# Linear attention and a top-two mixture of experts over 16 images

A Trainium2 kernel in raw Bass, and a series of changes to it. Each change is traced through the code, then its result is given.

The kernel takes 16 images of 128 channels by 1024 tokens through normalized linear attention, a residual, a second normalization, a top-two gate over 8 experts, and the expert layers. Each call of `body(b, a1, a2)` runs 32 slots in which up to three images are in flight: `b` in its experts, `a2` in its output projection and gate, `a1` in its attention front. SP moves data to and from DRAM, PE does matmuls and transposes, ACT and DVE read PSUM, and Pool does SBUF arithmetic such as the high and low splits and the sums into `x1_ch`. The two PSUM banks of `ab` are shared by the uses in `BANK_USES`: `claim` waits for the `READ_OUT` count of the previous use of the same bank. Other order between engines comes from counting semaphores, mostly awaited at image index times a per-image count, with a start `CREDIT` on `s_added` and `s_weighted`.

## The inputs

The reference program's inputs, by name, type and shape:

~~~text
x: float32 [16, 128, 32, 32]
L0_conv_W_qkv: float32 [384, 128]
L0_conv_W_out: float32 [128, 128]
L0_conv_b_out: float32 [128]
L0_conv_g_norm: float32 [128]
L0_conv_g_out: float32 [128]
L0_ffn_gate_w: float32 [128, 8]
L0_ffn_gate_b: float32 [8]
L0_ffn_W1: float32 [8, 128, 256]
L0_ffn_b1: float32 [8, 256]
L0_ffn_W2: float32 [8, 256, 128]
L0_ffn_b2: float32 [8, 128]
~~~

## The kernel

This version passes the check below. Parts that the changes do not touch are left out, as marked.

~~~python
from contextlib import ExitStack
import concourse.bass as bass
from concourse import mybir
ALU = mybir.AluOpType
ACT = mybir.ActivationFunctionType
X_AXIS = mybir.AxisListType.X
F32 = mybir.dt.float32
F32R = mybir.dt.float32r
P = 128
BATCH, CH, TOK = 16, 128, 1024
TILES = TOK // P
HALF = TOK // 2
HT = HALF // P
HEADS, HEAD_DIM = 4, 32
EXPERTS, HIDDEN = 8, 256
KT = HIDDEN // P
SLOTS = 2 * EXPERTS * KT
UNITS = 2 * EXPERTS
AHEAD = 3
HB = 4
LN_C_EPS, LN_T_EPS, RMS_EPS = 1e-6, 1e-5, 1e-12
BANK_USES = [("F0", 0, 2), ("F1", 1, 2), ("X0", 0, 1), ("X1", 1, 1), ("O0", 0, 2), ("O1", 1, 2),
             ("G0", 0, 2), ("G1", 1, 2), ("Q0", 0, 1), ("Q1", 1, 1), ("Q2", 0, 1), ("Q3", 1, 1),
             ("Q4", 0, 1), ("Q5", 1, 1), ("Q6", 0, 1), ("Q7", 1, 1), ("L", 0, 2), ("KT", 1, 1),
             ("KB", 0, 1), ("CW", 1, 2), ("C", 0, 1), ("T0", 1, 1), ("M", 0, 1), ("T1", 1, 1)]
BANK_OF = {name: bank for name, bank, _ in BANK_USES}
class Image:
    def __init__(self, pair, parity):
        self.pair, self.parity = pair, parity
        self.index = pair * 2 + parity
    def plus(self, n):
        return Image(self.pair + (self.parity + n) // 2, (self.parity + n) % 2)
def wait(eng, sem, value):
    if not isinstance(value, int) or value > 0:
        eng.wait_ge(sem, value)
def build(nc, x, w_qkv, w_out, b_out, g_norm, g_out, gate_w, gate_b, w1, b1, w2, b2, out):
# ... lines 37 to 40 left out
    scratch = nc.dram_tensor("routing_scratch", [2 * EXPERTS * TILES, P], F32, kind="Internal").ap()
    with ExitStack() as ctx:
        def sb(name, shape, dt=F32):
            return ctx.enter_context(nc.sbuf_tensor(name, shape, dt))
        def sem(name):
            return ctx.enter_context(nc.semaphore(name))
        hidden_ps = ctx.enter_context(nc.psum_tensor("hidden_ps", [P, HB, HALF], F32))
        y_ps = ctx.enter_context(nc.psum_tensor("y_ps", [P, 2, HALF], F32))
        ab = ctx.enter_context(nc.psum_tensor("ab", [P, 2, HALF], F32))
# ... lines 50 to 137 left out
        s_xf_split = sem("xf_split")
        s_lg_mm, s_gate, s_gate_exp = sem("logits"), sem("gate_step"), sem("gate_exp")
        s_cw_mm, s_cw_rows, s_scratch = sem("cw_transposed"), sem("cw_rows_done"), sem("cw_in_dram")
        s_cw_in = [[sem(f"cw_in{h}{q}") for q in range(2)] for h in range(2)]
        s_up, s_gelu, s_hi, s_lo = sem("up_done"), sem("gelu_done"), sem("high_done"), sem("low_done")
        s_down, s_weighted, s_added = sem("down_done"), sem("weighted_done"), sem("added_done")
        s_out = [[sem(f"stored{p}{h}") for h in range(2)] for p in range(2)]
        ST1, ST2, GATE = 5, 7, 19
        WREADY = 7
        POOL_CONSTS = 4 + EXPERTS
        CREDIT = 1
        READ_OUT = {"F0": (s_y, 2, 1), "F1": (s_y, 2, 2), "X0": (s_x_tok, 2, 1), "X1": (s_x_tok, 2, 2),
                    "O0": (s_x1_ch, 2, 1), "O1": (s_x1_ch, 2, 2), "G0": (s_xf_ch, 2, 1), "G1": (s_xf_ch, 2, 2),
                    "L": (s_gate, GATE, 1), "KT": (s_k_max, 2, 1), "KB": (s_k_sub, 1, 1), "CW": (s_cw_rows, 1, 1),
                    "C": (s_ctx, 2, 2), "T0": (s_q_ch, 2, 1), "M": (s_mix, 1, 1), "T1": (s_q_ch, 2, 2)}
        READ_OUT.update({f"Q{t}": (s_qkv, TILES, t + 1) for t in range(TILES)})
        def last_read_of(name, a1, a2):
            order = [n for n, bank, _ in BANK_USES if bank == BANK_OF[name]]
            stage = {n: st for n, _, st in BANK_USES}
            image = {1: a1, 2: a2}
            for n in reversed(order[:order.index(name)]):
                if image[stage[n]] is not None:
                    s, per, k = READ_OUT[n]
                    return s, image[stage[n]].index * per + k
            s, per, k = READ_OUT[order[-1]]
            before = (a1.index if a1 is not None else BATCH) - 1
            return s, before * per + k
        def run(eng, body):
            body(None, Image(0, 0), None)
            body(None, Image(0, 1), Image(0, 0))
            with eng.Fori(0, BATCH // 2 - 1) as pair:
                for parity in range(2):
                    b = Image(pair, parity)
                    body(b, b.plus(2), b.plus(1))
            body(Image(BATCH // 2 - 1, 0), None, Image(BATCH // 2 - 1, 1))
            body(Image(BATCH // 2 - 1, 1), None, None)
        block = ctx.enter_context(nc.Block())
        @block.sync
        def _(sp):
            def load_x(a):
                wait(sp, s_x_split, (a.index - 1) * 2)
                wait(sp, s_x_tr, (a.index - 1) * 2)
                sp.dma_start(x_sb[:, a.parity, :], x_dram[bass.ds(a.index * P, P), :]).then_inc(s_x_in[a.parity], 16)
            sp.dma_start(wqkv_raw, w_qkv.rearrange("(j o) c -> o j c", j=3)).then_inc(s_load_qkv, 16)
            sp.dma_start(g_norm_bc[:, :], g_norm.partition_broadcast(P)).then_inc(s_load_qkv, 16)
            load_x(Image(0, 0))
            sp.dma_start(w1_raw.rearrange("p (e h) -> p e h", e=EXPERTS), w1_dram).then_inc(s_load_experts, 16)
            sp.dma_start(w2_raw.rearrange("p (e d) -> p e d", d=CH), w2_dram).then_inc(s_load_experts, 16)
            def body(b, a1, a2):
                if a1 is not None and not (b is None and a2 is None):
                    load_x(a1)
                if b is not None:
                    store(b, 0)
                if a2 is not None:
                    rows = EXPERTS * TILES
                    wait(sp, s_cw_rows, a2.index + 1)
                    sp.dma_start(scratch[a2.parity * rows:(a2.parity + 1) * rows, :], cw_rows[:, :]).then_inc(s_scratch, 16)
                    sp.wait_ge(s_scratch, (a2.index + 1) * 16)
                    for h in range(2):
                        if b is not None:
                            sp.wait_ge(s_weighted, b.index * UNITS + (h + 1) * EXPERTS + CREDIT)
                        elif h == 1:
                            sp.wait_ge(s_wsplit, 4)
                        for q in range(2):
                            half_rows = scratch[a2.parity * rows:(a2.parity + 1) * rows, :].rearrange(
                                "(e t) n -> e t n", e=EXPERTS)[q * 4:q * 4 + 4, h * HT:(h + 1) * HT, :]
                            sp.dma_start(cw[:, h, q * 4:q * 4 + 4, :],
                                         half_rows.rearrange("e t n -> e (t n)").partition_broadcast(P)
                                         ).then_inc(s_cw_in[h][q], 16)
                if b is not None:
                    store(b, 1)
            def store(b, h):
                sp.wait_ge(s_added, b.index * UNITS + (h + 1) * EXPERTS + CREDIT)
                sp.dma_start(out_dram[bass.ds(b.index * P, P), h * HALF:(h + 1) * HALF],
                             x1_ch[:, b.parity, h * HALF:(h + 1) * HALF]).then_inc(s_out[b.parity][h], 16)
            run(sp, body)
            for p in range(2):
                for h in range(2):
                    sp.wait_ge(s_out[p][h], 16 * (BATCH // 2))
        @block.gpsimd
        def _(pool):
            def turnstile():
                pool.tensor_tensor(turn_out[:, :], turn_in[:, :], turn_in[:, :], ALU.add)
            pool.memset(ident[:, :], 0.0).then_inc(s_ident, 1)
            pool.memset(ones[:, :], 1.0).then_inc(s_const, 1)
            pool.memset(minus_half[:, :], -0.5).then_inc(s_const, 1)
            pool.memset(rms_eps[:, :], RMS_EPS).then_inc(s_const, 1)
            pool.memset(turn_in[:, :], 0.0).then_inc(s_const, 1)
            pool.memset(weighted[:, 0, 0:1], 0.0).then_inc(s_added, CREDIT)
            for e in range(EXPERTS):
                pool.memset(rank[:, e:e + 1], float(EXPERTS - e)).then_inc(s_const, 1)
            pool.wait_ge(s_ident, 1)
            pool.affine_select(out=ident[:, :], in_=ident[:, :], compare_op=ALU.not_equal, fill=1.0,
                               base=0, pattern=[[-1, P]], channel_multiplier=1).then_inc(s_ident, 1)
            pool.wait_ge(s_const, POOL_CONSTS)
            def add(b, s):
                u = s // KT
                h = u // EXPERTS
                dst = x1_ch[:, b.parity, h * HALF:(h + 1) * HALF]
                if u % EXPERTS == 0:
                    pool.wait_ge(s_x1_ch, b.index * 2 + h + 1)
                else:
                    pool.wait_ge(s_added, b.index * UNITS + u + CREDIT)
                pool.wait_ge(s_weighted, b.index * UNITS + u + 1 + CREDIT)
                pool.tensor_tensor(dst, dst, weighted[:, u % 2, :], ALU.add).then_inc(s_added, 1)
            def body(b, a1, a2):
                for s in range(SLOTS):
                    if a2 is not None:
                        n = a2.index
                        if s == 3:
                            wait(pool, s_y, n * 2)
                            pool.wait_ge(s_ss, n * 2 + 2)
                            pool.tensor_tensor(ss[:, 1, :], ss[:, 0, :], rms_eps[:, :], ALU.add).then_inc(s_rms, 1)
                            pool.wait_ge(s_rms, n * 2 + 1)
                            pool.tensor_tensor(r_rms[:, :], ss[:, 1, :], minus_half[:, :], ALU.pow).then_inc(s_rms, 1)
                        if s == 7:
                            pool.wait_ge(s_y, n * 2 + 2)
                            pool.tensor_tensor(x1_tok[:, :, :], x_tok[:, a2.parity, :, :], x1_tok[:, :, :],
                                               ALU.add).then_inc(s_x1, 1)
                        if s == 10:
                            pool.wait_ge(s_st2, n * ST2 + ST2)
                            pool.tensor_tensor(r2[:, :], st2[:, 3, :], minus_half[:, :], ALU.pow).then_inc(s_r2, 1)
                        if s == 14:
                            pool.wait_ge(s_xf_ch, n * 2 + 2)
                            if b is not None:
                                pool.wait_ge(s_up, b.index * SLOTS)
                            turnstile()
                            pool.tensor_scalar(xfh[:, a2.parity, :], xf_ch[:, :], 1.0, None, ALU.mult).then_inc(s_xf_split, 1)
                        if s == 15:
                            pool.wait_ge(s_xf_split, n * 2 + 1)
                            pool.tensor_tensor(xfl[:, a2.parity, :], xf_ch[:, :],
                                               xfh[:, a2.parity, :].bitcast(F32), ALU.subtract).then_inc(s_xf_split, 1)
                    if a1 is not None:
                        n = a1.index
                        if s == 5:
                            pool.wait_ge(s_x_in[a1.parity], a1.pair * 16 + 16)
                            wait(pool, s_qkv_mm, n * TILES)
                            turnstile()
                            pool.tensor_scalar(xh[:, :], x_sb[:, a1.parity, :], 1.0, None, ALU.mult).then_inc(s_x_split, 1)
                        if s == 6:
                            pool.wait_ge(s_x_split, n * 2 + 1)
                            pool.tensor_tensor(xl[:, :], x_sb[:, a1.parity, :], xh[:, :].bitcast(F32),
                                               ALU.subtract).then_inc(s_x_split, 1)
                        if s == 12:
                            wait(pool, s_qkv, n * TILES)
                            pool.wait_ge(s_st1, n * ST1 + ST1)
                            pool.tensor_tensor(r1[:, :], st1[:, 4, :], minus_half[:, :], ALU.pow).then_inc(s_r1, 1)
                        if s == 20:
                            pool.wait_ge(s_q_max, n + 1)
                            q = qkv[:, :, 0:P].rearrange("p t (h d) -> p t h d", d=HEAD_DIM)
                            m = q_stat[:, 0, :].rearrange("p (t h) -> p t h", h=HEADS).unsqueeze(3).broadcast_to(
                                (P, TILES, HEADS, HEAD_DIM))
                            pool.tensor_tensor(q, q, m, ALU.subtract).then_inc(s_q_sub, 1)
                        if s == 25:
                            pool.wait_ge(s_q_sum, n * 2 + 2)
                            q = qkv[:, :, 0:P].rearrange("p t (h d) -> p t h d", d=HEAD_DIM)
                            m = q_stat[:, 2, :].rearrange("p (t h) -> p t h", h=HEADS).unsqueeze(3).broadcast_to(
                                (P, TILES, HEADS, HEAD_DIM))
                            pool.tensor_tensor(q, q, m, ALU.mult).then_inc(s_q_norm, 1)
                    if b is not None and s % KT == 1 and s > 1:
                        add(b, s - KT)
                if b is not None:
                    add(b, SLOTS - 1)
            run(pool, body)
        @block.scalar
        def _(act):
# ... lines 304 to 310 left out
            def gelu(b, s):
                act.wait_ge(s_up, b.index * SLOTS + s + 1)
                bank = hidden_ps[:, s % HB, :]
                act.activation(bank, bank, ACT.Gelu, bias=b1_t[:, s % UNITS:s % UNITS + 1]).then_inc(s_gelu, 1)
            def high(b, s):
                act.wait_ge(s_gelu, b.index * SLOTS + s + 1)
                act.activation(gh[:, s % HB, :], hidden_ps[:, s % HB, :], ACT.Copy).then_inc(s_hi, 1)
            def body(b, a1, a2):
                for s in range(SLOTS):
                    if a2 is not None:
                        n = a2.index
                        if s in (1, 2):
                            h = s - 1
                            act.wait_ge(s_fin, n * 2 + h + 1)
                            act.activation(square[:, h, :], ab[:, h, :], ACT.Square).then_inc(s_square, 1)
                        if s in (10, 11):
                            h = s - 10
                            if h == 0:
                                for k in range(2):
                                    wait(act, s_out[a2.parity][k], a2.pair * 16)
                            act.wait_ge(s_o_tr, n * 2 + h + 1)
                            act.activation(x1_ch[:, a2.parity, h * HALF:(h + 1) * HALF], ab[:, h, :],
                                           ACT.Copy).then_inc(s_x1_ch, 1)
                        if s in (13, 14):
                            h = s - 13
                            act.wait_ge(s_g_tr, n * 2 + h + 1)
                            if h == 0:
                                wait(act, s_xf_split, n * 2)
                                wait(act, s_lg_mm, n)
                            act.activation(xf_ch[:, h * HALF:(h + 1) * HALF], ab[:, h, :], ACT.Copy).then_inc(s_xf_ch, 1)
                        if s == 23:
                            act.wait_ge(s_gate, n * GATE + 3)
                            act.activation(gate[:, 1, :, :], gate[:, 0, :, :], ACT.Exp).then_inc(s_gate_exp, 1)
                        if s == 26:
                            wait(act, s_scratch, n * 16)
                            act.wait_ge(s_cw_mm, n + 1)
                            act.activation(cw_rows[:, :], ab[0:EXPERTS * TILES, BANK_OF["CW"], 0:P],
                                           ACT.Copy).then_inc(s_cw_rows, 1)
                    if a1 is not None:
                        n = a1.index
                        if s in (8, 9):
                            h = s - 8
                            if h == 0:
                                wait(act, s_x1, n - 1)
                            act.wait_ge(s_x_tr, n * 2 + h + 1)
                            act.activation(x_tok[:, a1.parity, h * HT:(h + 1) * HT, :].rearrange("p t c -> p (t c)"),
# ... lines 357 to 362 left out
                        if s in (28, 29):
                            h = s - 28
                            act.wait_ge(s_q_tr, n * 2 + h + 1)
                            if h == 0:
                                wait(act, s_fin, (n - 1) * 2)
                            act.activation(q_ch[:, a1.parity, h * HALF:(h + 1) * HALF], ab[:, BANK_OF[f"T{h}"], :],
                                           ACT.Copy).then_inc(s_q_ch, 1)
# ... lines 370 to 384 left out
                    high(a2, 1)
            run(act, body)
        @block.vector
        def _(dve):
            for i in range(HEADS):
                rows = slice(i * HEAD_DIM, (i + 1) * HEAD_DIM)
                for j in range(HEADS):
                    dve.memset(head_mask[rows, j * HEAD_DIM:(j + 1) * HEAD_DIM],
                               float(HEAD_DIM) ** -0.5 if i == j else 0.0)
            dve.memset(cw_tok[:, 1, :, :], 0.0)
            dve.memset(w_mean[:, 0:1], 0.0).then_inc(s_weighted, CREDIT)
            dve.wait_ge(s_weighted, CREDIT)
            dve.wait_ge(s_const, POOL_CONSTS)
            dve.wait_ge(s_ident, 2)
            dve.wait_ge(s_load_qkv, 32)
            dve.tensor_tensor(wqkv_c, wqkv_raw, g_norm_bc[:, :].unsqueeze(1).broadcast_to((P, 3, P)),
                              ALU.mult).then_inc(s_wqkv, 1)
            dve.wait_ge(s_wqkv, 1)
            dve.tensor_reduce(w_mean[:, :], wqkv_c, X_AXIS, ALU.add).then_inc(s_wqkv, 1)
            dve.wait_ge(s_wqkv, 2)
            dve.tensor_scalar(w_mean[:, :], w_mean[:, :], 1.0 / CH, None, ALU.mult).then_inc(s_wqkv, 1)
            dve.wait_ge(s_wqkv, 3)
            for j in range(3):
# ... lines 408 to 417 left out
            dve.tensor_copy(w_out_t[:, :], ab[:, 1, 0:P]).then_inc(s_wready, 1)
            dve.tensor_copy(b1_t[:, :], ab[:, 1, P:P + EXPERTS * KT]).then_inc(s_wready, 1)
            dve.tensor_copy(b2_t[:, :], ab[:, 1, P + 16:P + 16 + EXPERTS]).then_inc(s_wready, 1)
            def split_experts():
                dve.wait_ge(s_load_experts, 32)
                w1f, w2f = (w[:, :, :].rearrange("p e n -> p (e n)") for w in (w1h, w2h))
                dve.tensor_copy(w1f, w1_raw).then_inc(s_wsplit, 1)
                dve.tensor_copy(w2f, w2_raw).then_inc(s_wsplit, 1)
                dve.wait_ge(s_wsplit, 2)
                dve.tensor_tensor(w1l[:, :, :].rearrange("p e n -> p (e n)"), w1_raw, w1f.bitcast(F32),
                                  ALU.subtract).then_inc(s_wsplit, 1)
                dve.tensor_tensor(w2l[:, :, :].rearrange("p e n -> p (e n)"), w2_raw, w2f.bitcast(F32),
                                  ALU.subtract).then_inc(s_wsplit, 1)
            def low(b, s):
                dve.wait_ge(s_hi, b.index * SLOTS + s + 1)
                dve.tensor_tensor(gl[:, s % HB, :], hidden_ps[:, s % HB, :], gh[:, s % HB, :].bitcast(F32),
                                  ALU.subtract).then_inc(s_lo, 1)
            def weigh(b, s):
                u = s // KT
                h, e = u // EXPERTS, u % EXPERTS
                if e % 4 == 0:
                    dve.wait_ge(s_cw_in[h][e // 4], b.index * 16 + 16)
                dve.wait_ge(s_added, b.index * UNITS + u - 1 + CREDIT)
                dve.wait_ge(s_down, b.index * UNITS + u + 1)
                dve.scalar_tensor_tensor(out=weighted[:, u % 2, :], in0=y_ps[:, u % 2, :], scalar=b2_t[:, e:e + 1],
                                         in1=cw[:, h, e, :], op0=ALU.add, op1=ALU.mult).then_inc(s_weighted, 1)
            def body(b, a1, a2):
                for s in range(SLOTS):
                    if a2 is not None:
                        n = a2.index
                        if s in (2, 3):
                            h = s - 2
                            if h == 0:
                                wait(dve, s_rms, n * 2)
                            dve.wait_ge(s_square, n * 2 + h + 1)
                            dve.tensor_reduce(ss[:, 0, h * HT:(h + 1) * HT],
                                              square[:, h, :].rearrange("p (t c) -> p t c", c=CH),
                                              X_AXIS, ALU.add).then_inc(s_ss, 1)
                        if s in (5, 6):
                            h = s - 5
                            dve.wait_ge(s_rms, n * 2 + 2)
                            if h == 0:
                                wait(dve, s_o_tr, n * 2)
                                wait(dve, s_xf, n)
                            for t in range(h * HT, (h + 1) * HT):
                                k = t - h * HT
# ... lines 464 to 467 left out
                        if s in (8, 9):
                            h = s - 8
                            dve.wait_ge(s_x1, n + 1)
                            if h == 0:
                                wait(dve, s_r2, n)
                            for t in range(h * HT, (h + 1) * HT):
                                last = dve.bn_stats(bn2[:, t, :], x1_tok[:, t, :])
# ... lines 475 to 477 left out
                            dve.wait_ge(s_st2, base + 1)
                            stats2(base)
                        if s == 11:
                            dve.wait_ge(s_r2, n + 1)
                            wait(dve, s_g_tr, n * 2)
                            for t in range(TILES):
                                last = dve.tensor_scalar(xf_tok[:, t, :], x1_tok[:, t, :], st2[:, 5, t:t + 1],
                                                         r2[:, t:t + 1], ALU.subtract, ALU.mult)
                            last.then_inc(s_xf, 1)
                        if s == 18:
                            gate_scores(n)
                        if s == 24:
                            gate_pick(n)
                    if a1 is not None:
                        attention(s, a1, a2)
                    if b is not None:
                        if s + AHEAD - 1 < SLOTS:
                            low(b, s + AHEAD - 1)
                        elif a2 is not None:
                            low(a2, s + AHEAD - 1 - SLOTS)
                        if s % KT == KT - 1:
                            weigh(b, s)
                if b is None and a2 is None:
# ... lines 501 to 504 left out
            def stats2(base):
                def then(ins, k):
                    ins.then_inc(s_st2, 1)
                    dve.wait_ge(s_st2, base + k)
# ... lines 509 to 512 left out
                dve.tensor_scalar(st2[:, 5, :], st2[:, 4, :], 0.5, None, ALU.mult)
                dve.tensor_scalar(st2[:, 1, :], st2[:, 1, :], 1.0 / CH, LN_T_EPS, ALU.mult, ALU.add).then_inc(s_st2, 1)
                then(dve.scalar_tensor_tensor(out=st2[:, 2, :], in0=st2[:, 0, :], scalar=0.25, in1=st2[:, 0, :],
                                              op0=ALU.mult, op1=ALU.mult), 6)
                dve.tensor_tensor(st2[:, 3, :], st2[:, 1, :], st2[:, 2, :], ALU.add).then_inc(s_st2, 1)
            def stats1(base):
                def then(ins, k):
                    ins.then_inc(s_st1, 1)
                    dve.wait_ge(s_st1, base + k)
                mean_e, m2_e, mean_o, m2_o = (bn1[:, :, k] for k in (1, 2, 4, 5))
                dve.tensor_tensor(st1[:, 0, :], mean_e, mean_o, ALU.subtract)
                then(dve.tensor_tensor(st1[:, 1, :], m2_e, m2_o, ALU.add), 2)
                dve.tensor_scalar(st1[:, 3, :], st1[:, 1, :], 1.0 / CH, RMS_EPS * LN_C_EPS / CH, ALU.mult, ALU.add)
                then(dve.scalar_tensor_tensor(out=st1[:, 2, :], in0=st1[:, 0, :], scalar=0.25, in1=st1[:, 0, :],
                                              op0=ALU.mult, op1=ALU.mult), 3)
                then(dve.tensor_tensor(st1[:, 2, :], st1[:, 2, :], st1[:, 3, :], ALU.add), 4)
                dve.tensor_scalar(st1[:, 4, :], st1[:, 2, :], 1.0 + RMS_EPS / CH, None, ALU.mult).then_inc(s_st1, 1)
            def gate_step(n, k, ins):
                ins.then_inc(s_gate, 1)
                dve.wait_ge(s_gate, n * GATE + k)
            def over_experts(k):
                return gate_stat[:, k, :].unsqueeze(2).broadcast_to((P, TILES, EXPERTS))
            def gate_scores(n):
                logits = ab[:, BANK_OF["L"], 0:TILES * EXPERTS].rearrange("p (t e) -> p t e", e=EXPERTS)
                dve.wait_ge(s_lg_mm, n + 1)
                gate_step(n, 1, dve.tensor_tensor(gate[:, 2, :, :], logits, gate_b_bc[:, :].unsqueeze(1).broadcast_to(
                    (P, TILES, EXPERTS)), ALU.add))
                gate_step(n, 2, dve.tensor_reduce(gate_stat[:, 0, :], gate[:, 2, :, :], X_AXIS, ALU.max))
                dve.tensor_tensor(gate[:, 0, :, :], gate[:, 2, :, :], over_experts(0), ALU.subtract).then_inc(s_gate, 1)
            def gate_pick(n):
                dve.wait_ge(s_gate_exp, n + 1)
                ranks = rank[:, :].unsqueeze(1).broadcast_to((P, TILES, EXPERTS))
                g = lambda k: gate[:, k, :, :]
                gate_step(n, 4, dve.tensor_reduce(gate_stat[:, 1, :], g(1), X_AXIS, ALU.add))
                gate_step(n, 5, dve.reciprocal(gate_stat[:, 2, :], gate_stat[:, 1, :]))
                gate_step(n, 6, dve.tensor_tensor(g(2), g(1), over_experts(2), ALU.mult))
                gate_step(n, 7, dve.tensor_reduce(gate_stat[:, 3, :], g(2), X_AXIS, ALU.max))
                gate_step(n, 8, dve.tensor_tensor(g(3), g(2), over_experts(3), ALU.is_equal))
                gate_step(n, 9, dve.tensor_tensor(g(3), g(3), ranks, ALU.mult))
                gate_step(n, 10, dve.tensor_reduce(gate_stat[:, 4, :], g(3), X_AXIS, ALU.max))
                gate_step(n, 11, dve.tensor_tensor(g(3), g(3), over_experts(4), ALU.is_equal))
                gate_step(n, 12, dve.scalar_tensor_tensor(out=g(4), in0=g(3), scalar=-2.0, in1=g(2),
                                                          op0=ALU.mult, op1=ALU.add))
                gate_step(n, 13, dve.tensor_reduce(gate_stat[:, 5, :], g(4), X_AXIS, ALU.max))
                gate_step(n, 14, dve.tensor_tensor(g(5), g(4), over_experts(5), ALU.is_equal))
                gate_step(n, 15, dve.tensor_tensor(g(5), g(5), ranks, ALU.mult))
                gate_step(n, 16, dve.tensor_reduce(gate_stat[:, 6, :], g(5), X_AXIS, ALU.max))
                gate_step(n, 17, dve.tensor_tensor(g(5), g(5), over_experts(6), ALU.is_equal))
                gate_step(n, 18, dve.tensor_tensor(g(3), g(3), g(5), ALU.add))
                wait(dve, s_cw_mm, n)
                dve.tensor_tensor(cw_tok[:, 0, :, :].rearrange("p e t -> p t e"), g(3), g(2), ALU.mult).then_inc(s_gate, 1)
            def attention(s, a1, a2):
                n = a1.index
                if s in (10, 12):
                    h = (s - 10) // 2
                    dve.wait_ge(s_x_tok, n * 2 + h + 1)
                    if h == 0:
                        wait(dve, s_r1, n)
                    for t in range(h * HT, (h + 1) * HT):
                        last = dve.bn_stats(bn1[:, t, :], x_tok[:, a1.parity, t, :])
# ... lines 573 to 576 left out
                if s in (14, 15, 16, 17):
                    for t in (2 * (s - 14), 2 * (s - 14) + 1):
                        if t == 0:
                            dve.wait_ge(s_r1, n + 1)
                            wait(dve, s_c_mm, n)
                            wait(dve, s_q_tr, n * 2)
                        dve.wait_ge(s_qkv_mm, n * TILES + t + 1)
                        bank = BANK_OF[f"Q{t}"]
# ... lines 585 to 591 left out
                if s == 20:
                    wait(dve, s_kt_mm, n)
                    dve.tensor_reduce(k_part[:, :], qkv[:, :, P:2 * P].rearrange("p t c -> p c t"),
                                      X_AXIS, ALU.max).then_inc(s_k_part, 1)
                if s == 21:
                    dve.wait_ge(s_kt_mm, n + 1)
                    dve.tensor_reduce(k_max[:, :], ab[:, BANK_OF["KT"], 0:P], X_AXIS, ALU.max).then_inc(s_k_max, 1)
                    dve.wait_ge(s_k_max, n * 2 + 1)
                    dve.tensor_scalar(k_diag[:, :], ident[:, :], k_max[:, 0:1], None, ALU.mult).then_inc(s_k_max, 1)
# ... lines 601 to 605 left out
                if s == 25:
                    dve.wait_ge(s_exp, n * 2 + 1)
                    dve.tensor_reduce(q_stat[:, 1, :].rearrange("p (t h) -> p t h", h=HEADS),
                                      qkv[:, :, 0:P].rearrange("p t (h d) -> p t h d", d=HEAD_DIM),
                                      X_AXIS, ALU.add).then_inc(s_q_sum, 1)
                    dve.wait_ge(s_q_sum, n * 2 + 1)
                    dve.reciprocal(q_stat[:, 2, :], q_stat[:, 1, :]).then_inc(s_q_sum, 1)
                if s == 27:
                    dve.wait_ge(s_c_mm, n + 1)
                    wait(dve, s_m_mm, n)
                    wait(dve, s_mix, n)
                    dve.tensor_tensor(ctx_t[:, :], ab[:, BANK_OF["C"], 0:P], head_mask[:, :], ALU.mult).then_inc(s_ctx, 1)
                    dve.reciprocal(k_recip[:, :], ab[:, BANK_OF["C"], P:P + 1]).then_inc(s_ctx, 1)
                if s == 29:
                    dve.wait_ge(s_m_mm, n + 1)
                    wait(dve, s_fin, (n - 1) * 2)
                    dve.scalar_tensor_tensor(out=mix[:, a1.parity, :], in0=ab[:, BANK_OF["M"], 0:P],
                                             scalar=k_recip[:, 0:1], in1=b_out_bc[:, :], op0=ALU.mult,
                                             op1=ALU.add).then_inc(s_mix, 1)
            run(dve, body)
        @block.tensor
        def _(pe):
            def parts(out_ap, lhs, rhs, start, stop):
                (lh, ll), (rh, rl) = lhs, rhs
                pe.matmul(out_ap, lh, rh, start=start, stop=False)
                pe.matmul(out_ap, ll, rh, start=False, stop=False)
                return pe.matmul(out_ap, lh, rl, start=False, stop=stop)
            def up(b, s):
                e, k, h = s // KT % EXPERTS, s % KT, s // UNITS
                if s == 0:
                    pe.wait_ge(s_xf_split, b.index * 2 + 2)
                cols = slice(h * HALF, (h + 1) * HALF)
                rows = slice(k * P, (k + 1) * P)
                parts(hidden_ps[:, s % HB, :], (w1h[:, e, rows], w1l[:, e, rows]),
                      (xfh[:, b.parity, cols], xfl[:, b.parity, cols]), True, True).then_inc(s_up, 1)
            def down(b, s):
                u, e, k = s // KT, s // KT % EXPERTS, s % KT
                if k == 0:
                    pe.wait_ge(s_weighted, b.index * UNITS + u - 1 + CREDIT)
                pe.wait_ge(s_lo, b.index * SLOTS + s + 1)
                last = parts(y_ps[:, u % 2, :], (w2h[:, e * KT + k, :], w2l[:, e * KT + k, :]),
                             (gh[:, s % HB, :], gl[:, s % HB, :]), k == 0, k == KT - 1)
                if k == KT - 1:
                    last.then_inc(s_down, 1)
            pe.wait_ge(s_wqkv, 6)
            pe.wait_ge(s_ident, 2)
            pe.wait_ge(s_const, POOL_CONSTS)
            for j in range(3):
                last = pe.transpose(ab[:, 0, j * P:(j + 1) * P], wqkv_raw[:, j, :], ident[:, :])
            last.then_inc(s_wtr, 1)
            pe.wait_ge(s_load_small, 16 * 7)
            n = EXPERTS * KT
            pe.transpose(ab[:, 1, 0:P], w_out_raw[:, :], ident[:, :])
            pe.transpose(ab[:, 1, P:P + n], b1_raw[:, :], ident[0:n, 0:n])
            pe.transpose(ab[:, 1, P + n:P + n + EXPERTS], b2_raw[:, :],
                         ident[0:EXPERTS, 0:EXPERTS]).then_inc(s_wtr, 1)
            pe.wait_ge(s_wready, WREADY)
            def body(b, a1, a2):
                def claim(name):
                    s, count = last_read_of(name, a1, a2)
                    wait(pe, s, count)
                    return ab[:, BANK_OF[name], :]
                def turn(name, src, done):
                    bank = claim(name)
                    for k in range(HT):
                        last = pe.transpose(bank[:, k * P:(k + 1) * P], src(k), ident[:, :])
                    last.then_inc(done, 1)
                for s in range(SLOTS):
                    if a2 is not None:
                        n = a2.index
                        if s in (0, 1):
# ... lines 677 to 680 left out
                            for k in range(HT):
                                t = s * HT + k
                                last = pe.matmul(bank[:, k * P:(k + 1) * P], q_ch[:, a2.parity, t * P:(t + 1) * P],
                                                 mix[:, a2.parity, :], start=True, stop=True)
                            last.then_inc(s_fin, 1)
                        if s in (9, 10):
                            if s == 9:
                                pe.wait_ge(s_x1, n + 1)
                            turn(f"O{s - 9}", lambda k: x1_tok[:, (s - 9) * HT + k, :], s_o_tr)
                        if s in (12, 13):
                            if s == 12:
                                pe.wait_ge(s_xf, n + 1)
                            turn(f"G{s - 12}", lambda k: xf_tok[:, (s - 12) * HT + k, :], s_g_tr)
                        if s == 18:
                            pe.wait_ge(s_xf_ch, n * 2 + 2)
                            bank = claim("L")
                            for t in range(TILES):
                                last = pe.matmul(bank[:, t * EXPERTS:(t + 1) * EXPERTS], xf_ch[:, t * P:(t + 1) * P],
                                                 gate_w_sb[:, :], start=True, stop=True)
                            last.then_inc(s_lg_mm, 1)
                        if s == 25:
                            pe.wait_ge(s_gate, n * GATE + GATE)
                            pe.transpose(claim("CW")[:, 0:P],
                                         cw_tok[:, :, :, :].rearrange("p a e t -> p (a e t)"), ident[:, :]).then_inc(s_cw_mm, 1)
                    if a1 is not None:
                        n = a1.index
                        if s in (7, 8):
                            if s == 7:
                                pe.wait_ge(s_x_in[a1.parity], a1.pair * 16 + 16)
                            turn(f"X{s - 7}", lambda k: x_sb[:, a1.parity, ((s - 7) * HT + k) * P:((s - 7) * HT + k + 1) * P],
                                 s_x_tr)
# ... lines 712 to 714 left out
                            for t in (2 * (s - 14), 2 * (s - 14) + 1):
                                cols = slice(t * P, (t + 1) * P)
                                parts(claim(f"Q{t}")[:, 0:3 * P], (xh[:, cols], xl[:, cols]),
                                      (wqkv_h[:, :], wqkv_l[:, :]), True, True).then_inc(s_qkv_mm, 1)
                        if s == 20:
                            pe.wait_ge(s_k_part, n + 1)
                            pe.transpose(claim("KT")[:, 0:P], k_part[:, :], ident[:, :]).then_inc(s_kt_mm, 1)
                        if s == 22:
                            pe.wait_ge(s_k_max, n * 2 + 2)
                            pe.matmul(claim("KB")[:, 0:P], ones[:, :], k_diag[:, :], start=True,
                                      stop=True).then_inc(s_kb_mm, 1)
                        if s == 26:
                            pe.wait_ge(s_exp, n * 2 + 2)
                            bank = claim("C")
                            for t in range(TILES):
                                pe.matmul(bank[:, 0:P], qkv[:, t, 2 * P:3 * P], qkv[:, t, P:2 * P],
                                          start=t == 0, stop=t == TILES - 1)
                            for t in range(TILES):
                                last = pe.matmul(bank[:, P:P + 2], qkv[:, t, P:2 * P], ones[:, 0:2],
# ... lines 734 to 754 left out
_INS = ['x', 'L0_conv_W_qkv', 'L0_conv_W_out', 'L0_conv_b_out', 'L0_conv_g_norm', 'L0_conv_g_out',
        'L0_ffn_gate_w', 'L0_ffn_gate_b', 'L0_ffn_W1', 'L0_ffn_b1', 'L0_ffn_W2', 'L0_ffn_b2']
_OUTS = [((16, 128, 32, 32), 'float32')]
def kernel(**inputs):
# ... lines 759 to 764 left out
    for name in _INS:
        a = _np.ascontiguousarray(inputs[name])
        arrays[f"in_{name}_dram"] = a
        args.append(nc.dram_tensor(f"in_{name}_dram", a.shape, _mybir.dt.from_np(a.dtype), kind="ExternalInput").ap())
    for i, (shape, dtype) in enumerate(_OUTS):
        dt = _mybir.dt.from_np(_np.dtype(dtype))
        args.append(nc.dram_tensor(f"out_{i}_dram", shape, dt, kind="ExternalOutput").ap())
# ... lines 772 to 776 left out
~~~

## The check

Each version is built for the chip and then run in the instruction-level simulator with its race detector on. The run must end, and the outputs must be finite and agree with the reference within bounds. A version can fail by a data race (a PSUM bank conflict among them), a semaphore race, a deadlock, NaN or inf, wrong values, a read of memory that it has not written, or a refusal by the build. The simulator fills memory that was never written with NaN and refuses most reads of bytes that still belong to an earlier tile.

## Change 1, to the kernel above

~~~diff
--- before.py
+++ after.py
@@ -272,7 +272,6 @@
                         if s == 5:
                             pool.wait_ge(s_x_in[a1.parity], a1.pair * 16 + 16)
                             wait(pool, s_qkv_mm, n * TILES)
-                            turnstile()
                             pool.tensor_scalar(xh[:, :], x_sb[:, a1.parity, :], 1.0, None, ALU.mult).then_inc(s_x_split, 1)
                         if s == 6:
                             pool.wait_ge(s_x_split, n * 2 + 1)
@@ -391,11 +390,7 @@
                 for j in range(HEADS):
                     dve.memset(head_mask[rows, j * HEAD_DIM:(j + 1) * HEAD_DIM],
                                float(HEAD_DIM) ** -0.5 if i == j else 0.0)
-            dve.memset(cw_tok[:, 1, :, :], 0.0)
             dve.memset(w_mean[:, 0:1], 0.0).then_inc(s_weighted, CREDIT)
-            dve.wait_ge(s_weighted, CREDIT)
-            dve.wait_ge(s_const, POOL_CONSTS)
-            dve.wait_ge(s_ident, 2)
             dve.wait_ge(s_load_qkv, 32)
             dve.tensor_tensor(wqkv_c, wqkv_raw, g_norm_bc[:, :].unsqueeze(1).broadcast_to((P, 3, P)),
                               ALU.mult).then_inc(s_wqkv, 1)
~~~

The change drops the `turnstile()` call before the `xh` split on Pool and, on the Vector engine, the memset of `cw_tok[:, 1, :, :]` and the start-up waits on `s_weighted`, `s_const` and `s_ident`. Two things are to be checked: whether every element of `cw_tok` that the "CW" transpose reads has been written, and whether the Vector engine's reads of `ident` and `rank` stay ordered after Pool's writes.

`gate_pick` ends with a `tensor_tensor` into `cw_tok[:, 0, :, :]`, 8 experts by 8 tiles, which are columns 0 to 63 of the 128 that the "CW" transpose reads. Columns 64 to 127 lose the write that the memset gave them, so the simulator supplies NaN there. The transpose computes `in.T @ identity`, so input column c lands in output partition c alone. The read that `READ_OUT` lists for "CW" is the copy to `cw_rows` from `ab[0:EXPERTS * TILES, ...]`, partitions 0 to 63, so the NaN goes no further.

On DVE, `ident` is read for `k_diag` after `dve.wait_ge(s_kt_mm, n + 1)`, and `rank` in slot 24, after slot 18 awaited `s_lg_mm`. Both counts come from PE instructions queued behind `pe.wait_ge(s_ident, 2)` and `pe.wait_ge(s_const, POOL_CONSTS)`, so Pool's writes come first. The memset of `w_mean` and the later `tensor_reduce` stay apart on DVE's in-order queue, with a `tensor_tensor` and the `s_wqkv` wait between. `turnstile()` raised no semaphore, and the `xh` write keeps both its waits.

Verdict: it passes the check.

Result: the version passed the check.

## Change 2, to the kernel above

~~~diff
--- before.py
+++ after.py
@@ -260,7 +260,7 @@
                         if s == 14:
                             pool.wait_ge(s_xf_ch, n * 2 + 2)
                             if b is not None:
-                                pool.wait_ge(s_up, b.index * SLOTS)
+                                pool.wait_ge(s_up, b.index * SLOTS + AHEAD)
                             turnstile()
                             pool.tensor_scalar(xfh[:, a2.parity, :], xf_ch[:, :], 1.0, None, ALU.mult).then_inc(s_xf_split, 1)
                         if s == 15:
~~~

The change raises the count of `s_up` that Pool awaits before it writes `xfh` in slot 14 from `b.index * SLOTS` to `b.index * SLOTS + AHEAD`. Two things are to be checked: whether `s_up` can reach the new count without needing this Pool step or a later one, and whether every earlier `up` read of `xfh[:, a2.parity, :]` is covered by that count.

`s_up` is raised once per `up`, 32 times an image, so the new count stands for `up(b, 0)` to `up(b, 2)`. Those need `s_xf_split` at `b.index * 2 + 2`, which Pool produced one body earlier, when image `b` was `a2`. In this body DVE's slot 0 runs `low(b, s + AHEAD - 1)`, that is `low(b, 2)`, and waits for `s_hi` at `b.index * 32 + 3`. `high` waits for the same count of `s_gelu`, and `gelu` for the same count of `s_up`. Pool's slot 10 already waits for `s_st2` at `n * ST2 + ST2`, which DVE completes after its slot 0. When Pool arrives at slot 14, `s_up` has therefore reached the count, and nothing from slot 14 onward is needed for it.

The step writes `xfh[:, a2.parity, :]` with `a2` one image after `b`. On PE, the earlier readers of that parity are the `up` calls of image `b.index - 1`, the last of which brings `s_up` to `b.index * 32`. Matmuls complete in program order, so a count three higher covers all those reads. For `b.index` 0 there is no earlier reader of parity 1.

Verdict: it passes the check.

Result: the version passed the check.

## Change 3, to the kernel above

~~~diff
--- before.py
+++ after.py
@@ -649,7 +649,6 @@
                     last.then_inc(s_down, 1)
             pe.wait_ge(s_wqkv, 6)
             pe.wait_ge(s_ident, 2)
-            pe.wait_ge(s_const, POOL_CONSTS)
             for j in range(3):
                 last = pe.transpose(ab[:, 0, j * P:(j + 1) * P], wqkv_raw[:, j, :], ident[:, :])
             last.then_inc(s_wtr, 1)
~~~

The change removes the Tensor engine's start-up wait for `s_const` to reach `POOL_CONSTS`, and leaves its waits on `s_wqkv` and `s_ident`. Two things are to be checked: whether the start-up transposes read `ident` only after `affine_select` has finished it, and whether the "KB" and "C" matmuls' reads of `ones` are ordered after Pool's memset through the semaphores that remain.

`ident` gets its first `s_ident` count from the memset and its second from `affine_select`, which Pool issues after `pool.wait_ge(s_ident, 1)`. PE keeps `pe.wait_ge(s_ident, 2)` ahead of the transposes of `wqkv_raw`. A count of 2 needs the finished `affine_select`, so every transpose reads the complete identity.

`ones` is written by Pool's second memset. `affine_select` is queued behind that memset and behind the other constants. The Trainium skill's GPSIMD Engine Reference says that an instruction completes when all eight cores are done and that a core begins the next instruction after its own share of the last. The second `s_ident` count therefore stands behind the write of `ones` on every core.

A second path leads to the same order. "KB" waits for `s_k_max` at `n * 2 + 2`, raised by DVE in its body, and DVE passed `dve.wait_ge(s_const, POOL_CONSTS)` at start-up, where 4 + 8 = 12 counts all the constants. "C" reads `ones[:, 0:2]` in slot 26, behind "KB" in slot 22 on the same PE queue. Both reads follow the memset.

Verdict: it passes the check.

Result: the version passed the check.

## Change 4, on top of change 3

~~~diff
--- before.py
+++ after.py
@@ -690,7 +690,7 @@
                             if s == 12:
                                 pe.wait_ge(s_xf, n + 1)
                             turn(f"G{s - 12}", lambda k: xf_tok[:, (s - 12) * HT + k, :], s_g_tr)
-                        if s == 18:
+                        if s == 15:
                             pe.wait_ge(s_xf_ch, n * 2 + 2)
                             bank = claim("L")
                             for t in range(TILES):
~~~

The change moves the Tensor engine's logits matmuls, with their `claim("L")`, from slot 18 to slot 15 and leaves `BANK_USES` as it was. Two things are to be checked: whether `claim("L")` waits only for `s_qkv` counts whose matmuls are issued before it, and whether the claims of later "Q" tiles in bank 0 wait until `gate_scores` has read the logits.

In `BANK_USES` bank 0 still runs "Q0", "Q2", "Q4", "Q6", "L", "KB". `claim("L")` therefore takes "Q6" as the previous use and waits for `s_qkv` at `a1.index * 8 + 7`. PE now makes this claim in slot 15, in the `a2` block. The `a1` block issues tiles 2 and 3 later in slot 15 and tile 6 in slot 17.

In `body(None, Image(0, 1), Image(0, 0))`, `a1.index` is 1, so the claim needs 15. Slot 14 has issued tiles 0 and 1, which bring `s_qkv_mm` and then `s_qkv` to 10. DVE's slot 15 asks for t = 2 with `s_qkv_mm` at 8 + 2 + 1 = 11. PE would issue that product only after the claim, and the claim waits for reads that DVE makes only after that product. Both engines stand still.

The second place holds another fault. The claim of "Q2" waits for the read of "Q0", and the claims of "Q4" and "Q6" for "Q2" and "Q4". Only "KB" waits for the `s_gate` count of "L". Those products would overwrite columns 0 to 63 of the logits before slot 18 reads them. It is not met, because the logits are never issued.

Verdict: it deadlocks.

Result: the version deadlocked.

~~~text
DeadlockException: Deadlock detected!
simulate(): machine quiescent with 60 timeline(s) still parked — deadlock:
  core 0 I-1679: parked on SemWait { wait: SyncWait { sync_type: semaphore, id: 116, ant_name: Some("qkv_product"), wait_mode: sem_ge_imm, wait_value: Some(11), wait_reg: None }, receive_overhead_ns: 7 }
  core 0 I-1681: parked on DeviceAcquire { device: Engine { engine: DVE, component: WAIT_STAGE }, role: OTHER, parts: DeviceParts { mask: 65535, mode: 0 } }
  core 0 I-1683: parked on DeviceAcquire { device: Engine { engine: DVE, component: WAIT_STAGE }, role: OTHER, parts: DeviceParts { mask: 65535, mode: 0 } }
  core 0 I-1685: parked on DeviceAcquire { device: Engine { engine: DVE, component: WAIT_STAGE }, role: OTHER, parts: DeviceParts { mask: 65535, mode: 0 } }
[cut]
~~~
